# A change to a kernel

A Trainium2 kernel in raw Bass. Each change is traced through the code before it is run; then its result is given, and at the end why.

## The inputs

The reference program's inputs, by name, type and shape:

~~~text
x: float32 [3125, 256]
src: int32 [50000]
dst: int32 [50000]
L0_gnn_Wq: float32 [256, 256]
L0_gnn_Wk: float32 [256, 256]
L0_gnn_Wv: float32 [256, 256]
L0_gnn_O_w: float32 [256, 256]
L0_gnn_O_b: float32 [256]
L0_gnn_ln1_w: float32 [256]
L0_gnn_ln1_b: float32 [256]
L0_gnn_f1_w: float32 [256, 512]
L0_gnn_f1_b: float32 [512]
L0_gnn_f2_w: float32 [512, 256]
L0_gnn_f2_b: float32 [256]
L0_gnn_ln2_w: float32 [256]
L0_gnn_ln2_b: float32 [256]
L0_gnn_gru_w_ih: float32 [256, 768]
L0_gnn_gru_w_hh: float32 [256, 768]
L0_gnn_gru_b_ih: float32 [768]
L0_gnn_gru_b_hh: float32 [768]
L0_ffn_Wg: float32 [8, 256]
L0_ffn_bg: float32 [8]
L0_ffn_W1: float32 [8, 1024, 256]
L0_ffn_b1: float32 [8, 1024]
L0_ffn_W2: float32 [8, 256, 1024]
L0_ffn_b2: float32 [8, 256]
~~~

## The kernel

This version passes the check below. Parts that the changes do not touch are left out, as marked.

~~~python
import concourse.bass as bass
from concourse import mybir
from contextlib import ExitStack
F32 = mybir.dt.float32
I32 = mybir.dt.int32
U32 = mybir.dt.uint32
F32R = mybir.dt.float32r
ALU = mybir.AluOpType
ACT = mybir.ActivationFunctionType
AX = mybir.AxisListType
P = 128
NODES, EDGES, D = 3125, 50000, 256
HEADS = 8
DH = D // HEADS
TILES = -(-NODES // P)
NPAD = TILES * P
KC = D // P
SLOTS = 3
GE = 4
BATCHES = -(-EDGES // (SLOTS * GE * P))
GROUPS = BATCHES * SLOTS
COLS = GROUPS * GE
EPS = 1e-5
TILE_BITS = TILES.bit_length()
TILE_MAX = 1 << TILE_BITS
WINDOW = 2 * P
AT_MORE = SLOTS * TILE_BITS
BATCH_BITS = BATCHES.bit_length()
AHEAD = 2
X_LOADS = 5
PARTS = 2
PRODUCTS = ((0, 1), (1, 0), (0, 0))
# ... lines 33 to 39 stand in the diff
        psum = lambda name, shape: ctx.enter_context(nc.psum_tensor("attn_" + name, shape, F32))
        ident = keep["ident"]
        wqkv = sb("wqkv", [P, KC, 3 * D])
# ... lines 43 to 48 left out
        prob = sb("prob", [P, SLOTS, HEADS, HEADS])
# ... lines 50 to 57 left out
        qkv_ps = psum("qkv_ps", [P, SLOTS, 2, 512])
        x_loaded = [sem(f"x_loaded_{n}") for n in range(X_LOADS)]
        w_loaded, id_loaded = sem("w_loaded"), sem("id_loaded")
        var_ready, std_ready = sem("var_ready"), sem("std_ready")
        norm_ready, xnT_done, xnT_copied = sem("norm_ready"), sem("xnT_done"), sem("xnT_copied")
        qkv_done, qkv_copied = sem("qkv_done"), sem("qkv_copied")
        shifted, exped, prob_ready = sem("shifted"), sem("exped"), sem("prob_ready")
# ... lines 65 to 72 stand in the diff
                step(t, t, t)
            loops = TILES // SLOTS - 2
            with eng.Fori(0, loops) as k:
# ... lines 76 to 80 left out
        def _(sp):
            for n in range(X_LOADS):
                part = slice(n * X_TILES, (n + 1) * X_TILES)
                sp.dma_start(X[:, part, :], x_in[:, part, :]).then_inc(x_loaded[n], 16)
            sp.dma_start(ident[:, :], ins["ident"]).then_inc(id_loaded, 16)
            sp.dma_start(wqkv[:, :, :], w_in).then_inc(w_loaded, 16)
            sp.dma_start(keep["O_b"][:, :], ins["O_b"]).then_inc(bias_loaded, 16)
            def store(t, slot, n):
                sp.wait_ge(x1_ready, t + 1)
# ... lines 90 to 96 stand in the diff
            nc.vector.memset(keep["eps"][:, :], EPS)
            for n in range(X_LOADS):
                dve.wait_ge(x_loaded[n], 16)
                for t in range(n * X_TILES, (n + 1) * X_TILES):
                    nc.vector.bn_stats(stats[:, t, :], X[:, t, :])
# ... lines 102 to 108 left out
            def norm(t, slot, n):
# ... lines 110 to 112 left out
                nc.vector.tensor_scalar(xn[:, slot, :], X[:, bass.ds(t, 1), :].rearrange("p a d -> p (a d)"),
                                        moments[:, bass.ds(t, 1), 0:1].rearrange("p a d -> p (a d)"), rstd[:, bass.ds(t, 1)],
                                        ALU.subtract, ALU.mult).then_inc(norm_ready, 1)
            def step(t, slot, n):
# ... lines 117 to 121 left out
                shape = [P, HEADS, HEADS, DH]
# ... lines 123 to 133 left out
                nc.vector.tensor_tensor(s, s, bcast(greatest[:, :], 2, [P, HEADS, HEADS]), ALU.subtract).then_inc(shifted, 1)
            def normalize(t, slot):
# ... lines 136 to 140 left out
                nc.vector.tensor_tensor(prob[:, slot, :, :], prob[:, slot, :, :], bcast(total[:, :], 2, [P, HEADS, HEADS]),
                                        ALU.mult).then_inc(prob_ready, 1)
            norm(0, 0, 0)
            norm(1, 1, 1)
            over_tiles(dve, step)
            normalize(TILES - 1, (TILES - 1) % SLOTS)
# ... lines 147 to 158 stand in the diff
            def copy_qkv(t, slot, n):
                act.wait_ge(qkv_done, t + 1)
# ... lines 161 to 163 left out
                nc.scalar.activation(qkv[:, slot, 0:D], qkv_ps[:, slot, 0, 0:D], ACT.Copy, scale=float(DH) ** -0.5)
                nc.scalar.activation(qkv[:, slot, D:half], qkv_ps[:, slot, 0, D:half], ACT.Copy)
                nc.scalar.activation(qkv[:, slot, half:], qkv_ps[:, slot, 1, 0:half], ACT.Copy)
                act.drain().then_inc(qkv_copied, 1)
            def keep_x1(t):
                act.wait_ge(x1_summed, t + 1)
                nc.scalar.activation(X1[:, bass.ds(t, 1), :].rearrange("p a d -> p (a d)"), x1_ps[:, 0:D], ACT.Copy).then_inc(x1_ready, 1)
# ... lines 171 to 189 left out
        def _(pe):
            pe.wait_ge(id_loaded, 16)
            pe.wait_ge(w_loaded, 16)
            def transpose_xn(t, slot, n):
                pe.wait_ge(norm_ready, t + 1)
                if n:
                    pe.wait_ge(xnT_copied, t)
                for c in range(KC):
                    mm = nc.tensor.transpose(xnT_ps[:, c * P:(c + 1) * P], xn[:, slot, c * P:(c + 1) * P], ident[:, :])
                mm.then_inc(xnT_done, 1)
            def project(t, slot, n):
                pe.wait_ge(xnT_copied, t + 1)
                if n >= SLOTS:
                    pe.wait_ge(qkv_copied, t - SLOTS + 1)
                for half in range(2):
                    for c in range(KC):
                        mm = nc.tensor.matmul(qkv_ps[:, slot, half, 0:3 * D // 2], xnT[:, slot, c, :],
                                              wqkv[:, c, half * 3 * D // 2:(half + 1) * 3 * D // 2],
                                              start=(c == 0), stop=(c == KC - 1))
                mm.then_inc(qkv_done, 1)
            def sum_values(t, slot, n):
# ... lines 211 to 213 left out
                for g in range(HEADS):
                    mm = nc.tensor.matmul(x1_ps[:, 0:D], ident[:, :], vprod[:, slot, g, :], start=(g == 0), stop=(g == HEADS - 1))
                mm.then_inc(x1_summed, 1)
# ... lines 217 to 230 left out
        def _(pool):
            def keep_xn(t, slot, n):
                pool.wait_ge(norm_ready, t + 1)
                nc.gpsimd.tensor_tensor(tile_of(XN, t), xn[:, slot, :], keep["O_b"][:, :], ALU.add).then_inc(xn_kept, 1)
            pool.wait_ge(bias_loaded, 16)
            keep_xn(0, 0, 0)
            keep_xn(1, 1, 1)
            def step(t, slot, n):
                if n + 2 < TILES:
                    keep_xn(t + 2, (slot + 2) % SLOTS, n + 2)
                pool.wait_ge(prob_ready, t + 1)
                if n >= SLOTS:
                    pool.wait_ge(x1_summed, t - SLOTS + 1)
                shape = [P, HEADS, HEADS, DH]
                v = qkv[:, slot, 2 * D:3 * D].rearrange("p (g d) -> p g d", g=HEADS)
                nc.gpsimd.tensor_tensor(vprod[:, slot, :, :].rearrange("p g (h d) -> p g h d", h=HEADS),
                                        bcast(prob[:, slot, :, :].rearrange("p h g -> p g h"), 3, shape),
                                        bcast(v, 2, shape), ALU.mult).then_inc(vprod_ready, 1)
            over_tiles(pool, step)
# ... lines 250 to 252 left out
def load_kept(eng, names, ins, keep, loaded):
    for name, shape in names.items():
        whole = tuple(slice(None) for _ in shape)
        eng.dma_start(keep[name][whole], ins[name]).then_inc(loaded, 16)
    eng.wait_ge(loaded, 16 * len(names))
def pipeline(eng, count, slots, stages, warmup=0):
    span = max(lag for _, lag in stages)
    start = -(-(span + warmup + slots) // slots) * slots
    loops = (count - 1 - warmup - start) // slots
    def step(i, n):
        for work, lag in stages:
            if 0 <= n - lag < count:
                work(i - lag, (n - lag) % slots, n - lag)
    for i in range(start):
        step(i, i)
    with eng.Fori(0, loops) as k:
        for h in range(slots):
            step(k * slots + start + h, start + h)
    for i in range(start + loops * slots, count + span):
        step(i, i)
def tile_of(array, t):
    return array[:, bass.ds(t, 1), :].rearrange("p a d -> p (a d)")
def graph_phase(nc, X, XN, X1, S, x1_dram, ins, keep):
    FC = 2 * D // P
    with ExitStack() as ctx:
        sb = lambda name, shape, dt=F32: ctx.enter_context(nc.sbuf_tensor("graph_" + name, shape, dt))
        sem = lambda name: ctx.enter_context(nc.semaphore("graph_" + name))
        psum = lambda name, shape: ctx.enter_context(nc.psum_tensor("graph_" + name, shape, F32))
# ... lines 281 to 301 left out
        last = sb("last", [P, TILES])
        index = sb("index", [P, SLOTS, GE], I32)
        rows = sb("rows", [P, SLOTS, GE, D])
# ... lines 305 to 338 left out
        index_made, index_seen = sem("index_made"), sem("index_seen")
# ... lines 340 to 351 left out
        block = ctx.enter_context(nc.Block())
# ... lines 353 to 374 left out
                def part(k):
                    for work, lag in parts[k]:
                        if 0 <= n - lag < TILES:
                            work(i - lag, (n - lag) % SLOTS, n - lag)
# ... lines 379 to 400 left out
        def _(sp):
            sp.dma_start(dst[:, :], ins["dst"]).then_inc(dst_loaded, 16)
            sp.dma_start(src[:, :], ins["src"]).then_inc(src_loaded, 16)
            load_kept(sp, GNN_KEPT, ins, keep, kept_loaded)
        @block.gpsimd
        def _(pool):
            nc.gpsimd.iota(iota_w[:, :], [[1, WINDOW]], base=0, channel_multiplier=0, allow_small_or_imprecise_dtypes=True)
            nc.gpsimd.iota(iota_more[:, :], [[WINDOW, 1 + TILES // 2]], base=0, channel_multiplier=0, allow_small_or_imprecise_dtypes=True)
            pool.drain().then_inc(iota_made, 1)
            pool.wait_ge(ends_made, 1)
            nc.gpsimd.partition_all_reduce(ends_all[:, :, :].rearrange("p a g -> p (a g)"), ends[:, :, :].rearrange("p a g -> p (a g)"),
                                           P, bass.bass_isa.ReduceOp.max).then_inc(ends_reduced, 1)
            pool.wait_ge(src_loaded, 16)
            def gather(g, slot, n):
                if n >= SLOTS:
                    pool.wait_ge(group_summed, g - SLOTS + 1)
                nc.gpsimd.tensor_copy(index[:, slot, :], src[:, bass.ds(g * GE, GE)]).then_inc(index_made, 1)
                pool.wait_ge(index_made, g + 1)
                pool.sem_inc(index_seen, 1)
                for j in range(GE):
                    nc.gpsimd.indirect_dma_start(out=rows[:, slot, j, :], out_offset=None, in_=x1_dram,
                                                 in_offset=bass.IndirectOffsetOnAxis(ap=index[:, slot, j:j + 1].bitcast(U32), axis=0)).then_inc(rows_loaded[slot], 16)
            pipeline(pool, GROUPS, SLOTS, [(gather, 0)])
# ... lines 424 to 583 left out
        def _(act):
            def copy_attnT(t, slot, n):
# ... lines 586 to 588 left out
                nc.scalar.activation(attnT[:, :, :].rearrange("p c n -> p (c n)"), turned_ps[:, 0:D], ACT.Copy).then_inc(attnT_copied, 1)
# ... lines 590 to 592 left out
            def copy_h1T(t, slot, n):
# ... lines 594 to 596 left out
                nc.scalar.activation(h1T[:, slot, :, :].rearrange("p c n -> p (c n)"), turned_ps[:, 0:D], ACT.Copy).then_inc(h1T_copied, 1)
# ... lines 598 to 607 left out
            def copy_h2T(t, slot, n):
# ... lines 609 to 611 left out
                nc.scalar.activation(h2T[:, slot, :, :].rearrange("p c n -> p (c n)"), turned_ps[:, 0:D], ACT.Copy).then_inc(h2T_copied, 1)
# ... lines 613 to 627 left out
        def _(pe):
            def sum_window(slot, done):
# ... lines 630 to 633 left out
                mm.then_inc(done, 1)
# ... lines 635 to 638 left out
            def general(g, slot, b):
                _, more, before = unpack(pe, g)
                first_window(g, slot, b)
                with pe.If(more > 0):
                    with pe.Fori(0, more) as j:
                        pe.wait_ge(more_onehot, before + j + 1)
# ... lines 645 to 658 left out
            def transpose(source, made, done, user):
                def stage(t, slot, n):
                    whole = source[:, slot, :] if len(source.shape) == 3 else source
                    pe.wait_ge(made, t + 1)
                    turned_free(t, n, user)
                    for c in range(KC):
                        mm = nc.tensor.transpose(turned_ps[:, c * P:(c + 1) * P], whole[:, c * P:(c + 1) * P], ident[:, :])
                    mm.then_inc(done, 1)
# ... lines 667 to 672 left out
            def project(t, slot, n):
# ... lines 674 to 678 left out
                for c in range(KC):
                    mm = nc.tensor.matmul(out_ps[:, 0, :], attnT[:, c, :], keep["O_w"][:, c, :], start=(c == 0), stop=(c == KC - 1))
                mm.then_inc(attn_out_done, 1)
            def by_feature(ps, weights, chunks, first, hT, slot):
                for k in range(chunks):
                    for c in range(KC):
                        mm = nc.tensor.matmul(ps[:, k, :], weights[:, c, first + k * P:first + (k + 1) * P], hT[:, slot, c, :],
# ... lines 686 to 692 left out
            def down(t, slot, n):
# ... lines 694 to 698 left out
                for k in range(FC):
                    mm = nc.tensor.matmul(out_ps[:, 1, :], fT[:, slot, k, :], keep["f2_w"][:, k, :], start=(k == 0), stop=(k == FC - 1))
                mm.then_inc(f_out_done, 1)
# ... lines 702 to 714 left out
EXPERTS, HIDDEN, TOP = 8, 1024, 2
HC = HIDDEN // P
# ... lines 717 to 723 stand in the diff
    def __init__(self, nc, ctx, w1_in, w2_in):
        sb = lambda name, shape: ctx.enter_context(nc.sbuf_tensor(name, shape, F32))
# ... lines 726 to 751 stand in the diff
        psum = lambda name, shape: ctx.enter_context(nc.psum_tensor("route_" + name, shape, F32))
        ident, wg, bg = keep["ident"], keep["wg"], keep["bg"]
# ... lines 754 to 760 left out
        cand = sb("cand", [P, TILES, EXPERTS])
        chosen = sb("chosen", [P, TOP, TILES, EXPERTS])
        either = sb("either", [P, TILES, EXPERTS])
        best = sb("best", [P, TOP, TILES])
        top = sb("top", [P, TILES])
        ratio = sb("ratio", [P, TILES])
        scan = sb("scan", [P, 2, TILES, EXPERTS])
# ... lines 768 to 774 stand in the diff
        number = sb("number", [P, EXPERTS])
# ... lines 776 to 799 stand in the diff
                nc.vector.bn_stats(stats[:, t, :], X[:, t, :])
            dve.drain()
# ... lines 802 to 807 left out
            def norm(t, slot, n):
                if n >= SLOTS:
                    dve.wait_ge(xnT_copied, t - SLOTS + 1)
                nc.vector.tensor_scalar(xn[:, slot, :], tile_of(X, t), moments[:, bass.ds(t, 1), 0:1].rearrange("p a d -> p (a d)"),
                                        rstd[:, bass.ds(t, 1)], ALU.subtract, ALU.mult).then_inc(norm_made, 1)
# ... lines 813 to 837 left out
            nc.vector.tensor_tensor(ratio[:, :], best[:, 1, :], best[:, 0, :], ALU.subtract).then_inc(margin_made, 1)
# ... lines 839 to 869 left out
            nc.vector.tensor_copy(groups[:, EXPERTS:2 * EXPERTS], starts[:, now, :])
            nc.vector.tensor_scalar(starts[:, now, :], starts[:, now, :], float(SROWS), None, ALU.mult)
            dve.drain()
            nc.vector.tensor_tensor(rank[:, :, :], rank[:, :, :], bcast(starts[:, now, :], 1, full), ALU.add)
            dve.drain()
            for c in range(TOP):
                nc.vector.tensor_tensor(cand[:, :, :], rank[:, :, :], chosen[:, c, :, :], ALU.mult)
# ... lines 877 to 901 stand in the diff
            nc.scalar.activation(std[:, :], moments[:, :, 1:2].rearrange("p t a -> p (t a)"), ACT.Sqrt, bias=keep["eps"][:, 0:1]).then_inc(std_made, 1)
            def copy(t, slot, n):
                act.wait_ge(xnT_done, t + 1)
                if n >= SLOTS:
                    act.wait_ge(gate_done, t - SLOTS + 1)
                nc.scalar.activation(tile_of(XN, t), xn[:, slot, :], ACT.Copy)
                nc.scalar.activation(xnT[:, slot, :, :].rearrange("p c n -> p (c n)"), xnT_ps[:, 0:D], ACT.Copy).then_inc(xnT_copied, 1)
# ... lines 909 to 914 stand in the diff
                pe.wait_ge(norm_made, t + 1)
                if n:
                    pe.wait_ge(xnT_copied, t)
                for c in range(KC):
                    mm = nc.tensor.transpose(xnT_ps[:, c * P:(c + 1) * P], xn[:, slot, c * P:(c + 1) * P], ident[:, :])
                mm.then_inc(xnT_done, 1)
            def score(t, slot, n):
                pe.wait_ge(xnT_copied, t + 1)
                for c in range(KC):
                    mm = nc.tensor.matmul(gate_ps[:, bass.ds(t * EXPERTS, EXPERTS)], xnT[:, slot, c, :], wg[:, c, :], start=(c == 0), stop=(c == KC - 1))
                mm.then_inc(gate_done, 1)
            pe.wait_ge(kept_loaded, 16 * len(MOE_KEPT))
            pipeline(pe, TILES, SLOTS, [(transpose, 0), (score, 1)])
            pe.wait_ge(either_made, 1)
# ... lines 929 to 959 stand in the diff
        psum = lambda name, shape: ctx.enter_context(nc.psum_tensor("moe_" + name, shape, F32))
        ident, b1, b2 = keep["ident"], keep["b1"], keep["b2"]
        w1, w2 = weights.w1, weights.w2
        x = sb("x", [P, SG, D])
        xT = sb("xT", [P, PARTS, KC, SROWS])
        hT_whole = sb("hT_whole", [P, HC, SROWS])
        hT = sb("hT", [P, PARTS, HC, SROWS])
        y = sb("y", [P, SG, D])
        HB = 4
        h_ps = psum("h_ps", [P, HB, 512])
        xT_ps = psum("xT_ps", [P, KC, SROWS])
        y_ps = psum("y_ps", [P, SG, D])
# ... lines 972 to 978 stand in the diff
            count = eng.value_load(groups[0:1, bass.ds(e, 1)], min_val=1, max_val=MAX_SG)
# ... lines 980 to 1029 stand in the diff
                with pe.Fori(0, count) as j:
                    q = before + j
                    pe.wait_ge(xT_copied, q + 1)
                    for k in range(HC):
                        if k >= HB:
                            pe.wait_ge(h_made, q * HC + k - HB + 1)
                        for c in range(KC):
                            for a, b in PRODUCTS:
                                mm = nc.tensor.matmul(h_ps[:, k % HB, 0:SROWS], w1[:, slot, a, c, k * P:(k + 1) * P].bitcast(F32R), xT[:, b, c, :].bitcast(F32R),
                                                      start=(c == 0 and (a, b) == PRODUCTS[0]), stop=(c == KC - 1 and (a, b) == PRODUCTS[-1]))
                        mm.then_inc(h_done, 1)
                    transpose(q + 1)
                    for i in range(SG):
                        for k in range(HC):
                            if i == 0:
                                pe.wait_ge(h_split, q * HC + k + 1)
                            for a, b in PRODUCTS:
                                mm = nc.tensor.matmul(y_ps[:, i, :], hT[:, a, k, i * P:(i + 1) * P].bitcast(F32R), w2[:, slot, b, k, :].bitcast(F32R),
# ... lines 1048 to 1053 stand in the diff
        def _(act):
# ... lines 1055 to 1061 stand in the diff
                    for k in range(HC):
                        act.wait_ge(h_done, q * HC + k + 1)
                        nc.scalar.activation(hT_whole[:, k, :], h_ps[:, k % HB, 0:SROWS], ACT.Relu, bias=b1[:, bass.ds(e * HC + k, 1)]).then_inc(h_made, 1)
                    copy_xT(q + 1)
                    act.wait_ge(h_split, q * HC + HC)
            copy_xT(0)
            over_experts(act, expert)
        @block.vector
        def _(dve):
# ... lines 1071 to 1077 stand in the diff
                    for k in range(HC):
                        dve.wait_ge(h_made, q * HC + k + 1)
                        nc.vector.tensor_copy(hT[:, 0, k, :].bitcast(F32R), hT_whole[:, k, :])
                        dve.drain()
# ... lines 1082 to 1148 stand in the diff
        for name, shape in MOE_KEPT.items():
# ... lines 1150 to 1158 stand in the diff
           L0_ffn_W2, L0_ffn_b2):
    import numpy as np
    import concourse.bacc as bacc
    from concourse.bass_utils import run_bass_kernel_spmd as run
    def by_tile(a):
        return np.asarray(a).reshape(-1, P, a.shape[-1]).transpose(1, 0, 2)
# ... lines 1165 to 1186 left out
    ins = {name[3:]: nc.dram_tensor(name, a.shape, mybir.dt.from_np(a.dtype), kind="ExternalInput").ap() for name, a in arrays.items()}
    out = nc.dram_tensor("out", [NPAD, D], F32, kind="ExternalOutput").ap()
    build_program(nc, ins, out)
    result = run(nc, [arrays], core_ids=[0])
    return result.results[0]["out"][:NODES]
~~~

## The check

Each version is built for the chip and then run in the instruction-level simulator with its race detector on. The run must end, and the outputs must be finite and agree with the reference within bounds. A version can fail by a data race, a semaphore race, a deadlock, NaN or inf, wrong values, a read of memory that it has not written, or a refusal by the build. The simulator fills memory that was never written with NaN and refuses most reads of bytes that still belong to an earlier tile.

## Change 1, to the kernel above

~~~diff
--- before.py
+++ after.py
@@ -33,7 +33,7 @@
 X_TILES = TILES // X_LOADS
 def bcast(ap, axis, shape):
     return ap.unsqueeze(axis).broadcast_to(shape)
-def attention_phase(nc, X, XN, X1, S, x_in, w_in, x1_dram, xs_dram, ys_dram, ins, keep):
+def attention_phase(nc, X, XN, X1, S, x_in, w_in, x1_dram, y_dram, ins, keep):
     with ExitStack() as ctx:
         sb = lambda name, shape, dt=F32: ctx.enter_context(nc.sbuf_tensor("attn_" + name, shape, dt))
         sem = lambda name: ctx.enter_context(nc.semaphore("attn_" + name))
@@ -65,8 +65,7 @@
         vprod_ready, x1_ready, x1_stored = sem("vprod_ready"), sem("x1_ready"), sem("x1_stored")
         x1_summed = sem("x1_summed")
         bias_loaded, xn_kept = sem("bias_loaded"), sem("xn_kept")
-        s_cleared, slots_cleared = sem("s_cleared"), sem("slots_cleared")
-        fills = sum(-(-dram.shape[0] // P // TILES) for dram in (xs_dram, ys_dram))
+        s_cleared, padding_cleared = sem("s_cleared"), sem("padding_cleared")
         block = ctx.enter_context(nc.Block())
         def over_tiles(eng, step):
             for t in range(SLOTS):
@@ -90,7 +89,7 @@
                 sp.dma_start(x1_dram[bass.ds(t * P, P), :], X1[:, bass.ds(t, 1), :].rearrange("p a d -> p (a d)")).then_inc(x1_stored, 16)
             over_tiles(sp, store)
             sp.wait_ge(x1_stored, 16 * TILES)
-            sp.wait_ge(slots_cleared, 16 * fills)
+            sp.wait_ge(padding_cleared, 16 * TOP)
         @block.vector
         def _(dve):
             nc.vector.memset(S[:, :, :], 0.0).then_inc(s_cleared, 1)
@@ -147,12 +146,8 @@
         @block.scalar
         def _(act):
             act.wait_ge(s_cleared, 1)
-            for dram in (xs_dram, ys_dram):
-                per = dram.shape[0] // P
-                rows = dram.rearrange("(p r) d -> p r d", p=P)
-                for r in range(0, per, TILES):
-                    m = min(TILES, per - r)
-                    act.dma_start(rows[:, r:r + m, :], S[:, 0:m, :]).then_inc(slots_cleared, 16)
+            for c in range(TOP):
+                act.dma_start(y_dram[c * NPAD + NODES:(c + 1) * NPAD, :], S[0:NPAD - NODES, 0, :]).then_inc(padding_cleared, 16)
             def copy_xnT(t, slot, n):
                 act.wait_ge(xnT_done, t + 1)
                 nc.scalar.activation(xnT[:, slot, :, :].rearrange("p c n -> p (c n)"), xnT_ps[:, 0:D], ACT.Copy).then_inc(xnT_copied, 1)
@@ -717,7 +712,7 @@
 SG = 2
 SROWS = SG * P
 MAX_SG = (TOP * NODES + EXPERTS * SROWS) // SROWS
-SLOT_ROWS = MAX_SG * SROWS
+SLOT_TILES = MAX_SG * SG
 FAR = -3e38
 MOE_KEPT = dict(wg=[P, KC, EXPERTS], bg=[P, EXPERTS], b1=[P, EXPERTS * HC], b2=[P, EXPERTS, D])
 class Weights:
@@ -726,26 +721,22 @@
         self.nc, self.w1_in, self.w2_in = nc, w1_in, w2_in
         self.w1_whole, self.w2_whole = sb("w1_whole", [P, KC, HIDDEN]), sb("w2_whole", [P, HC, D])
         self.w1, self.w2 = sb("w1", [P, 2, PARTS, KC, HIDDEN]), sb("w2", [P, 2, PARTS, HC, D])
-        self.loaded, self.high_made, self.split_made, self.seen = [
-            ctx.enter_context(nc.semaphore(f"weights_{name}")) for name in ("loaded", "high_made", "split_made", "seen")]
-    def load(self, pool, e):
-        pool.dma_start(self.w1_whole[:, :, :], self.w1_in[bass.ds(e, 1), :, :, :].rearrange("a p c h -> p (a c) h")).then_inc(self.loaded, 16)
-        pool.dma_start(self.w2_whole[:, :, :], self.w2_in[bass.ds(e, 1), :, :, :].rearrange("a p c h -> p (a c) h")).then_inc(self.loaded, 16)
-    def split(self, pool, e, slot):
-        nc = self.nc
-        pool.wait_ge(self.loaded, e * 32 + 32)
-        pool.sem_inc(self.seen, 1)
+        self.loaded, self.high_made, self.split_made = [
+            ctx.enter_context(nc.semaphore(f"weights_{name}")) for name in ("loaded", "high_made", "split_made")]
+    def load(self, sp, e):
+        sp.dma_start(self.w1_whole[:, :, :], self.w1_in[bass.ds(e, 1), :, :, :].rearrange("a p c h -> p (a c) h")).then_inc(self.loaded, 16)
+        sp.dma_start(self.w2_whole[:, :, :], self.w2_in[bass.ds(e, 1), :, :, :].rearrange("a p c h -> p (a c) h")).then_inc(self.loaded, 16)
+    def make_high(self, act, e, slot):
+        act.wait_ge(self.loaded, e * 32 + 32)
         for whole, parts in ((self.w1_whole, self.w1), (self.w2_whole, self.w2)):
-            nc.gpsimd.tensor_copy(parts[:, slot, 0, :, :].bitcast(F32R), whole[:, :, :])
-        pool.drain().then_inc(self.high_made, 1)
-        pool.wait_ge(self.high_made, e + 1)
-        pool.sem_inc(self.seen, 1)
+            self.nc.scalar.activation(parts[:, slot, 0, :, :].bitcast(F32R), whole[:, :, :], ACT.Copy)
+        act.drain().then_inc(self.high_made, 1)
+    def make_rest(self, dve, e, slot):
+        dve.wait_ge(self.high_made, e + 1)
         for whole, parts in ((self.w1_whole, self.w1), (self.w2_whole, self.w2)):
-            nc.gpsimd.tensor_tensor(parts[:, slot, 1, :, :].bitcast(F32R), whole[:, :, :], parts[:, slot, 0, :, :], ALU.subtract)
-        pool.drain().then_inc(self.split_made, 1)
-        pool.wait_ge(self.split_made, e + 1)
-        pool.sem_inc(self.seen, 1)
-def route_phase(nc, X, XN, xs_dram, prob, place, groups, weights, ins, keep):
+            self.nc.vector.tensor_tensor(parts[:, slot, 1, :, :].bitcast(F32R), whole[:, :, :], parts[:, slot, 0, :, :], ALU.subtract)
+        dve.drain().then_inc(self.split_made, 1)
+def route_phase(nc, X, XN, xn_dram, prob, take, put, groups, weights, ins, keep):
     with ExitStack() as ctx:
         sb = lambda name, shape, dt=F32: ctx.enter_context(nc.sbuf_tensor("route_" + name, shape, dt))
         sem = lambda name: ctx.enter_context(nc.semaphore("route_" + name))
@@ -768,7 +759,17 @@
         rank = sb("rank", [P, TILES, EXPERTS])
         node = sb("node", [P, TILES])
         valid = sb("valid", [P, TILES])
-        spare = sb("spare", [P, TOP])
+        spare = sb("spare", [P, SLOT_TILES])
+        column = sb("column", [P, P])
+        place_i = sb("place_i", [P, TOP, TILES], I32)
+        slot_tile = sb("slot_tile", [P, TOP, TILES])
+        slot_row = sb("slot_row", [P, TOP, TILES])
+        token = sb("token", [P, TOP, TILES])
+        row_onehot = sb("row_onehot", [P, TOP, TILES, P])
+        token_at = sb("token_at", [P, TOP, TILES, SLOT_TILES])
+        used = sb("used", [P, SLOT_TILES])
+        from_row = sb("from_row", [P, SLOT_TILES])
+        to_row = sb("to_row", [P, SLOT_TILES])
         order = sb("order", [P, EXPERTS])
         below = sb("below", [P, P])
         ones = sb("ones", [P, P])
@@ -776,24 +777,30 @@
         number_i = sb("number_i", [P, EXPERTS], I32)
         starts = sb("starts", [P, 2, EXPERTS])
         place_f = sb("place_f", [P, TOP, TILES])
-        scatter_to = sb("scatter_to", [P, TILES, TOP], I32)
-        index = sb("index", [P, SLOTS, TOP], I32)
-        row = sb("row", [P, SLOTS, D])
         xnT_ps = psum("xnT_ps", [P, 512])
         gate_ps = psum("gate_ps", [P, 512])
         prefix_ps = psum("prefix_ps", [P, 512])
         count_ps = psum("count_ps", [P, 512])
+        slots_ps = psum("slots_ps", [P, 512])
         var_made, std_made, norm_made = sem("var_made"), sem("std_made"), sem("norm_made")
         xnT_done, xnT_copied, gate_done = sem("xnT_done"), sem("xnT_copied"), sem("gate_done")
         iotas_made, either_made, counted = sem("iotas_made"), sem("either_made"), sem("counted")
-        margin_made, ratio_made, place_made = sem("margin_made"), sem("ratio_made"), sem("place_made")
-        index_made, index_seen, row_made = sem("index_made"), sem("index_seen"), sem("row_made")
-        scattered = [sem(f"scattered_{s}") for s in range(SLOTS)]
+        margin_made, ratio_made = sem("margin_made"), sem("ratio_made")
+        onehots_made, slots_done, xn_stored = sem("onehots_made"), sem("slots_done"), sem("xn_stored")
         kept_loaded = sem("kept_loaded")
         block = ctx.enter_context(nc.Block())
         @block.sync
         def _(sp):
             load_kept(sp, MOE_KEPT, ins, keep, kept_loaded)
+            weights.load(sp, 0)
+            rows = xn_dram.rearrange("(t p) d -> p t d", p=P)
+            for n in range(X_LOADS):
+                part = slice(n * X_TILES, (n + 1) * X_TILES)
+                sp.wait_ge(xnT_copied, (n + 1) * X_TILES)
+                sp.dma_start(rows[:, part, :], XN[:, part, :]).then_inc(xn_stored, 16)
+            sp.wait_ge(weights.split_made, 1)
+            weights.load(sp, 1)
+            sp.wait_ge(xn_stored, 16 * X_LOADS)
         @block.vector
         def _(dve):
             for t in range(TILES):
@@ -877,25 +884,42 @@
                 dve.drain()
                 nc.vector.tensor_reduce(place_f[:, c, :], cand[:, :, :], AX.X, ALU.add)
                 dve.drain()
-            nc.vector.tensor_copy(place[:, :, :], place_f[:, :, :].rearrange("p c t -> p t c"))
-            nc.vector.tensor_scalar(valid[:, :], valid[:, :], -1.0, 1.0, ALU.mult, ALU.add)
-            dve.drain()
+            nc.vector.tensor_copy(place_i[:, :, :], place_f[:, :, :])
+            dve.drain()
+            nc.vector.tensor_scalar(place_i[:, :, :], place_i[:, :, :], P.bit_length() - 1, None, ALU.arith_shift_right)
+            dve.drain()
+            nc.vector.tensor_copy(slot_tile[:, :, :], place_i[:, :, :])
             for c in range(TOP):
-                nc.vector.scalar_tensor_tensor(place_f[:, c, :], valid[:, :], spare[:, c:c + 1], place_f[:, c, :], ALU.mult, ALU.add)
-            dve.drain()
-            nc.vector.tensor_copy(scatter_to[:, :, :], place_f[:, :, :].rearrange("p c t -> p t c"))
+                nc.vector.scalar_tensor_tensor(token[:, c, :], node[:, :], float(c * NPAD + 1), valid[:, :], ALU.add, ALU.mult)
+            dve.drain()
+            nc.vector.scalar_tensor_tensor(slot_row[:, :, :], slot_tile[:, :, :], -float(P), place_f[:, :, :], ALU.mult, ALU.add)
+            dve.drain()
+            for c in range(TOP):
+                nc.vector.tensor_tensor(row_onehot[:, c, :, :], bcast(column[:, :], 1, [P, TILES, P]), bcast(slot_row[:, c, :], 2, [P, TILES, P]), ALU.is_equal)
+                shape = [P, TILES, SLOT_TILES]
+                nc.vector.tensor_tensor(token_at[:, c, :, :], bcast(column[:, 0:SLOT_TILES], 1, shape), bcast(slot_tile[:, c, :], 2, shape), ALU.is_equal)
+                dve.drain()
+                nc.vector.tensor_tensor(token_at[:, c, :, :], token_at[:, c, :, :], bcast(token[:, c, :], 2, shape), ALU.mult)
+                dve.drain().then_inc(onehots_made, 1)
             dve.wait_ge(ratio_made, 1)
             nc.vector.tensor_scalar(top[:, :], ratio[:, :], 1.0, None, ALU.add)
-            dve.drain().then_inc(place_made, 1)
+            dve.drain()
             nc.vector.reciprocal(top[:, :], top[:, :])
             dve.drain()
             nc.vector.tensor_copy(prob[:, :, 0], top[:, :])
             nc.vector.tensor_tensor(prob[:, :, 1], top[:, :], ratio[:, :], ALU.mult)
-            def copy_row(t, slot, n):
-                if n >= SLOTS:
-                    dve.wait_ge(scattered[slot], 2 * 16 * (n // SLOTS) if isinstance(t, int) else (t - slot) // SLOTS * (2 * 16))
-                nc.vector.tensor_copy(row[:, slot, :], tile_of(XN, t)).then_inc(row_made, 1)
-            pipeline(dve, TILES, SLOTS, [(copy_row, 0)])
+            dve.wait_ge(slots_done, 1)
+            nc.vector.tensor_scalar(used[:, :], slots_ps[:, 0:SLOT_TILES], 0.0, None, ALU.is_gt)
+            nc.vector.scalar_tensor_tensor(to_row[:, :], slots_ps[:, 0:SLOT_TILES], -1.0, spare[:, :], ALU.add, ALU.subtract)
+            nc.vector.tensor_scalar(from_row[:, :], slots_ps[:, 0:SLOT_TILES], float(NPAD), -float(NPAD), ALU.is_gt, ALU.mult)
+            nc.vector.memset(take[:, SLOT_TILES:], 0)
+            dve.drain()
+            nc.vector.tensor_tensor(from_row[:, :], from_row[:, :], slots_ps[:, 0:SLOT_TILES], ALU.add)
+            nc.vector.tensor_tensor(to_row[:, :], to_row[:, :], used[:, :], ALU.mult)
+            dve.drain()
+            nc.vector.tensor_scalar(take[:, 0:SLOT_TILES], from_row[:, :], -1.0, 0.0, ALU.add, ALU.max)
+            nc.vector.tensor_tensor(put[:, :], to_row[:, :], spare[:, :], ALU.add)
+            weights.make_rest(dve, 0, 0)
         @block.scalar
         def _(act):
             act.wait_ge(var_made, 1)
@@ -909,6 +933,7 @@
             pipeline(act, TILES, SLOTS, [(copy, 0)])
             act.wait_ge(margin_made, 1)
             nc.scalar.activation(ratio[:, :], ratio[:, :], ACT.Exp).then_inc(ratio_made, 1)
+            weights.make_high(act, 0, 0)
         @block.tensor
         def _(pe):
             def transpose(t, slot, n):
@@ -929,31 +954,21 @@
             flat = either[:, :, :].rearrange("p t e -> p (t e)")
             nc.tensor.matmul(prefix_ps[:, 0:TILES * EXPERTS], below[:, :], flat, start=True, stop=True)
             nc.tensor.matmul(count_ps[:, 0:TILES * EXPERTS], ones[:, :], flat, start=True, stop=True).then_inc(counted, 1)
+            for c in range(TOP):
+                pe.wait_ge(onehots_made, c + 1)
+                for t in range(TILES):
+                    mm = nc.tensor.matmul(slots_ps[:, 0:SLOT_TILES], row_onehot[:, c, t, :], token_at[:, c, t, :],
+                                          start=(c == 0 and t == 0), stop=(c == TOP - 1 and t == TILES - 1))
+            mm.then_inc(slots_done, 1)
         @block.gpsimd
         def _(pool):
             f = dict(allow_small_or_imprecise_dtypes=True)
             nc.gpsimd.iota(node[:, :], [[P, TILES]], base=0, channel_multiplier=1, **f)
-            nc.gpsimd.iota(spare[:, :], [[P, TOP]], base=SLOT_ROWS, channel_multiplier=1, **f)
+            nc.gpsimd.iota(spare[:, :], [[0, MAX_SG], [P, SG]], base=TOP * NPAD, channel_multiplier=1, **f)
             nc.gpsimd.iota(order[:, :], [[-1, EXPERTS]], base=EXPERTS, channel_multiplier=0, **f)
+            nc.gpsimd.iota(column[:, :], [[1, P]], base=0, channel_multiplier=0, **f)
             nc.gpsimd.iota(below[:, :], [[1, P]], base=0, channel_multiplier=-1, **f).then_inc(iotas_made, 1)
-            weights.load(pool, 0)
-            weights.split(pool, 0, 0)
-            weights.load(pool, 1)
-            pool.wait_ge(place_made, 1)
-            def scatter(t, slot, n):
-                if n >= SLOTS:
-                    pool.wait_ge(scattered[slot], 2 * 16 * (n // SLOTS) if isinstance(t, int) else (t - slot) // SLOTS * (2 * 16))
-                nc.gpsimd.tensor_copy(index[:, slot, :], scatter_to[:, bass.ds(t, 1), :].rearrange("p a c -> p (a c)")).then_inc(index_made, 1)
-                pool.wait_ge(index_made, t + 1)
-                pool.wait_ge(row_made, t + 1)
-                pool.sem_inc(index_seen, 1)
-                for c in range(TOP):
-                    nc.gpsimd.indirect_dma_start(out=xs_dram, out_offset=bass.IndirectOffsetOnAxis(ap=index[:, slot, c:c + 1].bitcast(U32), axis=0),
-                                                 in_=row[:, slot, :], in_offset=None).then_inc(scattered[slot], 16)
-            pipeline(pool, TILES, SLOTS, [(scatter, 0)])
-            for s in range(SLOTS):
-                pool.wait_ge(scattered[s], 2 * 16 * len(range(s, TILES, SLOTS)))
-def expert_phase(nc, xs_dram, ys_dram, weights, groups, keep):
+def expert_phase(nc, xn_dram, y_dram, weights, take, put, groups, keep):
     with ExitStack() as ctx:
         sb = lambda name, shape, dt=F32: ctx.enter_context(nc.sbuf_tensor("moe_" + name, shape, dt))
         sem = lambda name: ctx.enter_context(nc.semaphore("moe_" + name))
@@ -972,7 +987,9 @@
         h_split, xT_high = sem("h_split"), sem("xT_high")
         x_loaded, xT_done, xT_copied = sem("x_loaded"), sem("xT_done"), sem("xT_copied")
         h_done, h_made, y_done, y_made, y_stored = sem("h_done"), sem("h_made"), sem("y_done"), sem("y_made"), sem("y_stored")
-        expert_done, weights_free = sem("expert_done"), sem("weights_free")
+        expert_done, take_made, put_made, y_free = sem("expert_done"), sem("take_made"), sem("put_made"), sem("y_free")
+        take_index = sb("take_index", [P, SG], I32)
+        put_index = sb("put_index", [P, SG], I32)
         weights_seen, ends_seen = sem("weights_seen"), sem("ends_seen")
         block = ctx.enter_context(nc.Block())
         def span(eng, e):
@@ -980,50 +997,54 @@
             before = eng.value_load(groups[0:1, bass.ds(e + EXPERTS, 1)], min_val=0, max_val=MAX_SG - 1)
             return count, before
         def over_experts(eng, body):
-            with eng.Fori(0, EXPERTS // 2) as k:
-                body(2 * k, 0)
-                body(2 * k + 1, 1)
+            with eng.Fori(0, EXPERTS // 2 - 1) as k:
+                body(2 * k, 0, True)
+                body(2 * k + 1, 1, True)
+            body(EXPERTS - 2, 0, True)
+            body(EXPERTS - 1, 1, False)
+        @block.sync
+        def _(sp):
+            with sp.Fori(2, EXPERTS) as e:
+                sp.wait_ge(weights.split_made, e)
+                weights.load(sp, e)
         @block.gpsimd
         def _(pool):
-            weights.split(pool, 1, 1)
-            weights.load(pool, 2)
-            def turn(e, slot):
-                pool.wait_ge(expert_done, e - 1)
-                pool.sem_inc(weights_free, 1)
-                weights.split(pool, e, slot)
-            with pool.Fori(1, EXPERTS // 2 - 1) as k:
-                for slot in range(2):
-                    turn(2 * k + slot, slot)
-                    weights.load(pool, 2 * k + slot + 1)
-            turn(EXPERTS - 2, 0)
-            weights.load(pool, EXPERTS - 1)
-            turn(EXPERTS - 1, 1)
-        @block.sync
-        def _(sp):
-            rows = lambda dram, q: dram[bass.ds(q * SROWS, SROWS), :].rearrange("(i p) d -> p i d", p=P)
-            last = EXPERTS - 1
-            count, before = span(sp, last)
-            sp.sem_inc(y_stored, 1)
-            sp.dma_start(x[:, :, :], rows(xs_dram, 0)).then_inc(x_loaded, 16)
-            with sp.Fori(0, before + count) as i:
+            def fetch(q):
+                nc.gpsimd.tensor_copy(take_index[:, :], take[:, bass.ds(q * SG, SG)]).then_inc(take_made, 1)
+                pool.wait_ge(take_made, q + 1)
+                pool.sem_inc(ends_seen, 1)
+                for i in range(SG):
+                    nc.gpsimd.indirect_dma_start(out=x[:, i, :], out_offset=None, in_=xn_dram,
+                                                 in_offset=bass.IndirectOffsetOnAxis(ap=take_index[:, i:i + 1].bitcast(U32), axis=0)).then_inc(x_loaded, 16)
+            def give(q):
+                nc.gpsimd.tensor_copy(put_index[:, :], put[:, bass.ds(q * SG, SG)]).then_inc(put_made, 1)
+                pool.wait_ge(put_made, q + 1)
+                pool.sem_inc(ends_seen, 1)
+                for i in range(SG):
+                    nc.gpsimd.indirect_dma_start(out=y_dram, out_offset=bass.IndirectOffsetOnAxis(ap=put_index[:, i:i + 1].bitcast(U32), axis=0),
+                                                 in_=y[:, i, :], in_offset=None).then_inc(y_stored, 16)
+            pool.sem_inc(y_free, 1)
+            count, before = span(pool, EXPERTS - 1)
+            fetch(0)
+            with pool.Fori(0, before + count) as i:
                 q = nc.s_assert_within(i, 0, MAX_SG - 1, skip_runtime_bounds_check_because="no routing fills more groups")
-                sp.wait_ge(xT_done, q + 1)
-                sp.dma_start(x[:, :, :], rows(xs_dram, q + 1)).then_inc(x_loaded, 16)
-                sp.wait_ge(y_made, q + 1)
-                sp.dma_start(rows(ys_dram, q), y[:, :, :]).then_inc(y_stored, 16)
-            sp.wait_ge(y_stored, (before + count) * 16 + 1)
-            sp.sem_inc(ends_seen, 1)
-            sp.wait_ge(x_loaded, (before + count) * 16 + 16)
-            sp.sem_inc(ends_seen, 1)
+                pool.wait_ge(xT_done, q + 1)
+                fetch(q + 1)
+                pool.wait_ge(y_made, q + 1)
+                give(q)
+                pool.wait_ge(y_stored, q * (16 * SG) + 16 * SG)
+                pool.sem_inc(y_free, 1)
+            pool.wait_ge(x_loaded, (before + count) * (16 * SG) + 16 * SG)
+            pool.sem_inc(ends_seen, 1)
         @block.tensor
         def _(pe):
             def transpose(q):
-                pe.wait_ge(x_loaded, q * 16 + 16)
+                pe.wait_ge(x_loaded, q * (16 * SG) + 16 * SG)
                 for c in range(KC):
                     for i in range(SG):
                         mm = nc.tensor.transpose(xT_ps[:, c, i * P:(i + 1) * P], x[:, i, c * P:(c + 1) * P], ident[:, :])
                 mm.then_inc(xT_done, 1)
-            def expert(e, slot):
+            def expert(e, slot, more):
                 count, before = span(pe, e)
                 pe.wait_ge(weights.split_made, e + 1)
                 pe.sem_inc(weights_seen, 1)
@@ -1048,6 +1069,7 @@
                                                       start=(k == 0 and (a, b) == PRODUCTS[0]), stop=(k == HC - 1 and (a, b) == PRODUCTS[-1]))
                     mm.then_inc(y_done, 1)
                 pe.drain().then_inc(expert_done, 1)
+            pe.sem_inc(expert_done, 1)
             transpose(0)
             over_experts(pe, expert)
         @block.scalar
@@ -1055,7 +1077,11 @@
             def copy_xT(q):
                 act.wait_ge(xT_done, q + 1)
                 nc.scalar.activation(xT[:, 0, :, :].bitcast(F32R), xT_ps[:, :, :], ACT.Copy).then_inc(xT_high, 1)
-            def expert(e, slot):
+            def expert(e, slot, more):
+                if more:
+                    act.wait_ge(expert_done, e + 1)
+                    act.sem_inc(weights_seen, 1)
+                    weights.make_high(act, e + 1, 1 - slot)
                 count, before = span(act, e)
                 with act.Fori(0, count) as j:
                     q = before + j
@@ -1071,7 +1097,9 @@
             def split_xT(q):
                 dve.wait_ge(xT_high, q + 1)
                 nc.vector.tensor_tensor(xT[:, 1, :, :].bitcast(F32R), xT_ps[:, :, :], xT[:, 0, :, :], ALU.subtract).then_inc(xT_copied, 1)
-            def expert(e, slot):
+            def expert(e, slot, more):
+                if more:
+                    weights.make_rest(dve, e + 1, 1 - slot)
                 count, before = span(dve, e)
                 with dve.Fori(0, count) as j:
                     q = before + j
@@ -1082,67 +1110,60 @@
                         nc.vector.tensor_tensor(hT[:, 1, k, :].bitcast(F32R), hT_whole[:, k, :], hT[:, 0, k, :], ALU.subtract).then_inc(h_split, 1)
                     split_xT(q + 1)
                     dve.wait_ge(y_done, q + 1)
-                    dve.wait_ge(y_stored, q * 16 + 1)
+                    dve.wait_ge(y_free, q + 1)
                     nc.vector.tensor_tensor(y[:, :, :], y_ps[:, :, :],
                                             b2[:, bass.ds(e, 1), :].broadcast_to([P, SG, D]), ALU.add).then_inc(y_made, 1)
             split_xT(0)
             over_experts(dve, expert)
-def combine_phase(nc, X, ys_dram, prob, place, out):
+def combine_phase(nc, X, y_dram, prob, out):
     with ExitStack() as ctx:
         sb = lambda name, shape, dt=F32: ctx.enter_context(nc.sbuf_tensor("sum_" + name, shape, dt))
         sem = lambda name: ctx.enter_context(nc.semaphore("sum_" + name))
-        index = sb("index", [P, SLOTS, TOP], I32)
-        y = sb("y", [P, SLOTS, TOP, D])
-        result = sb("result", [P, SLOTS, D])
-        index_made, index_seen = sem("index_made"), sem("index_seen")
-        y_loaded = [sem(f"y_loaded_{s}") for s in range(SLOTS)]
-        result_made, stored = sem("result_made"), [sem(f"stored_{s}") for s in range(SLOTS)]
+        y = sb("y", [P, TOP, TILES, D])
+        y_loaded = [sem(f"y_loaded_{n}") for n in range(X_LOADS)]
+        result_made, stored = sem("result_made"), sem("stored")
         block = ctx.enter_context(nc.Block())
-        @block.gpsimd
-        def _(pool):
-            def gather(t, slot, n):
-                if n >= SLOTS:
-                    pool.wait_ge(result_made, t - SLOTS + 1)
-                nc.gpsimd.tensor_copy(index[:, slot, :], place[:, bass.ds(t, 1), :].rearrange("p a c -> p (a c)")).then_inc(index_made, 1)
-                pool.wait_ge(index_made, t + 1)
-                pool.sem_inc(index_seen, 1)
-                for c in range(TOP):
-                    nc.gpsimd.indirect_dma_start(out=y[:, slot, c, :], out_offset=None, in_=ys_dram,
-                                                 in_offset=bass.IndirectOffsetOnAxis(ap=index[:, slot, c:c + 1].bitcast(U32), axis=0)).then_inc(y_loaded[slot], 16)
-            pipeline(pool, TILES, SLOTS, [(gather, 0)])
+        part = lambda n: slice(n * X_TILES, (n + 1) * X_TILES)
+        def load(eng, c):
+            rows = y_dram[c * NPAD:(c + 1) * NPAD, :].rearrange("(t p) d -> p t d", p=P)
+            for n in range(X_LOADS):
+                eng.dma_start(y[:, c, part(n), :], rows[:, part(n), :]).then_inc(y_loaded[n], 16)
+        @block.sync
+        def _(sp):
+            load(sp, 0)
+            rows = out.rearrange("(t p) d -> p t d", p=P)
+            for n in range(X_LOADS):
+                sp.wait_ge(result_made, n + 1)
+                sp.dma_start(rows[:, part(n), :], X[:, part(n), :]).then_inc(stored, 16)
+            sp.wait_ge(stored, 16 * X_LOADS)
+        @block.scalar
+        def _(act):
+            load(act, 1)
         @block.vector
         def _(dve):
-            def add(t, slot, n):
-                dve.wait_ge(y_loaded[slot], 2 * 16 * (n // SLOTS + 1) if isinstance(t, int) else (t - slot) // SLOTS * 32 + 32)
-                if n >= SLOTS:
-                    dve.wait_ge(stored[slot], 16 * (n // SLOTS) if isinstance(t, int) else (t - slot) // SLOTS * 16)
-                nc.vector.scalar_tensor_tensor(result[:, slot, :], y[:, slot, 0, :], prob[:, bass.ds(t, 1), 0:1].rearrange("p a c -> p (a c)"), tile_of(X, t), ALU.mult, ALU.add)
-                dve.drain()
-                nc.vector.scalar_tensor_tensor(result[:, slot, :], y[:, slot, 1, :], prob[:, bass.ds(t, 1), 1:2].rearrange("p a c -> p (a c)"), result[:, slot, :], ALU.mult, ALU.add).then_inc(result_made, 1)
-            pipeline(dve, TILES, SLOTS, [(add, 0)])
-        @block.sync
-        def _(sp):
-            def store(t, slot, n):
-                sp.wait_ge(result_made, t + 1)
-                sp.dma_start(out[bass.ds(t * P, P), :], result[:, slot, :]).then_inc(stored[slot], 16)
-            pipeline(sp, TILES, SLOTS, [(store, 0)])
-            for s in range(SLOTS):
-                sp.wait_ge(stored[s], 16 * len(range(s, TILES, SLOTS)))
+            for n in range(X_LOADS):
+                dve.wait_ge(y_loaded[n], 16 * TOP)
+                for c in range(TOP):
+                    for t in range(n * X_TILES, (n + 1) * X_TILES):
+                        nc.vector.scalar_tensor_tensor(X[:, t, :], y[:, c, t, :], prob[:, t, c:c + 1], X[:, t, :], ALU.mult, ALU.add)
+                    dve.drain()
+                dve.drain().then_inc(result_made, 1)
 def build_program(nc, ins, out):
     x1_dram = nc.dram_tensor("x1_rows", [NPAD, D], F32).ap()
-    xs_dram = nc.dram_tensor("slot_inputs", [SLOT_ROWS + TOP * P, D], F32).ap()
-    ys_dram = nc.dram_tensor("slot_outputs", [SLOT_ROWS, D], F32).ap()
+    xn_dram = nc.dram_tensor("xn_rows", [NPAD, D], F32).ap()
+    y_dram = nc.dram_tensor("y_rows", [TOP * NPAD + SG * P, D], F32).ap()
     with ExitStack() as ctx:
         sb = lambda name, shape, dt=F32: ctx.enter_context(nc.sbuf_tensor(name, shape, dt))
         X, XN = sb("X", [P, TILES, D]), sb("XN", [P, TILES, D])
         prob = sb("prob", [P, TILES, TOP])
-        place = sb("place", [P, TILES, TOP], I32)
+        take = sb("take", [P, SLOT_TILES + SG], I32)
+        put = sb("put", [P, SLOT_TILES], I32)
         groups = sb("groups", [P, 2 * EXPERTS], I32)
         keep = dict(ident=sb("ident", [P, P]), eps=sb("eps", [P, 1]), O_b=sb("O_b", [P, D]))
         with ExitStack() as gnn:
             X1 = gnn.enter_context(nc.sbuf_tensor("X1", [P, TILES, D], F32))
             S = gnn.enter_context(nc.sbuf_tensor("S", [P, TILES + 1, D], F32))
-            attention_phase(nc, X, XN, X1, S, ins["x"], ins["w_qkv"], x1_dram, xs_dram, ys_dram, ins, keep)
+            attention_phase(nc, X, XN, X1, S, ins["x"], ins["w_qkv"], x1_dram, y_dram, ins, keep)
             for name, shape in GNN_KEPT.items():
                 keep[name] = gnn.enter_context(nc.sbuf_tensor(name, shape, F32))
             graph_phase(nc, X, XN, X1, S, x1_dram, ins, keep)
@@ -1150,9 +1171,9 @@
             keep[name] = sb(name, shape)
         with ExitStack() as moe:
             weights = Weights(nc, moe, ins["w1"], ins["w2"])
-            route_phase(nc, X, XN, xs_dram, prob, place, groups, weights, ins, keep)
-            expert_phase(nc, xs_dram, ys_dram, weights, groups, keep)
-        combine_phase(nc, X, ys_dram, prob, place, out)
+            route_phase(nc, X, XN, xn_dram, prob, take, put, groups, weights, ins, keep)
+            expert_phase(nc, xn_dram, y_dram, weights, take, put, groups, keep)
+        combine_phase(nc, X, y_dram, prob, out)
 def kernel(x, src, dst, L0_gnn_Wq, L0_gnn_Wk, L0_gnn_Wv, L0_gnn_O_w, L0_gnn_O_b, L0_gnn_ln1_w, L0_gnn_ln1_b,
            L0_gnn_f1_w, L0_gnn_f1_b, L0_gnn_f2_w, L0_gnn_f2_b, L0_gnn_ln2_w, L0_gnn_ln2_b, L0_gnn_gru_w_ih,
            L0_gnn_gru_w_hh, L0_gnn_gru_b_ih, L0_gnn_gru_b_hh, L0_ffn_Wg, L0_ffn_bg, L0_ffn_W1, L0_ffn_b1,
~~~

### Trace

1. Hunks in order.
   - Attention: `padding_cleared` replaces `slots_cleared`; two DMAs from `S[0:75, 0, :]` fill rows of `y_dram`.
   - `Weights`: loads move to SP, the high part to ACT and the rest to DVE; semaphore `seen` goes.
   - Route: new buffers `column`, `place_i`, `row_onehot`, `token_at`, `used`, `from_row`, `to_row`; a fifth PSUM bank `slots_ps`; the scatter goes, and SP stores `XN` to `xn_dram`.
   - Route DVE and PE: slot tables `take` and `put` come from one-hot matmuls.
   - Expert: Pool gathers `x` and scatters `y`; `y_free` is new; ACT and DVE prepare the weights of e+1.
   - Combine: whole-`y` loads on two queues, with `X` updated in place.
   - Build: `xn_dram`, `y_dram`, `take`, `put`.

2. Constants. TILES = 25, NPAD = 3200, MAX_SG = (6250 + 2048) // 256 = 32 and SLOT_TILES = 64. `y_dram` has 6400 + 256 = 6656 rows. `take` is [P, 66].

3. Space in route. `X` and `XN` take 51200 bytes, the weights 8192 + 8192 + 32768 + 32768 = 81920, MOE_KEPT 8544, and the kept items with `take`, `put`, `prob` and `groups` about 2.3 KB. That is about 144 KB. The large additions are `row_onehot`, 2·25·128·4 = 25600, and `token_at`, 12800. `xn` and `xnT` (3 KB each by their use) and the small arrays come to roughly 20 KB. The sum is about 203,000 bytes, while the Trainium skill's SBUF page gives roughly 208 KiB (212,992). Some declarations are left out, but the margin is about 10 KB. Five PSUM banks of eight fit. In combine, `y` takes 51200 after the weights are freed.

4. Padding rows. Would combine read unwritten rows? It reads `y_dram[c*NPAD:(c+1)*NPAD]`. Rows 3125..3199 and 6325..6399 are never targets of valid tokens. The DMA on ACT writes exactly `c * NPAD + NODES:(c + 1) * NPAD`, after `s_cleared`, and SP waits `padding_cleared` 32 before the phase ends, so a later rewrite of `S` cannot interfere. Covered.

5. Tokens. `place_i` is shifted right by `P.bit_length() - 1` = 7, giving the tile; `slot_row` is place − 128·tile, with drains between. `token` is (node + c·3200 + 1)·valid. The old code turned `valid` into its complement before multiplying by `spare`, so here it is 1 on real nodes. Token values are 1..3125 and 3201..6325, and 0 for padding, so a padding node adds zero wherever its place points. `node`, `spare` and `column` are all issued before the iota that increments `iotas_made`; the DVE wait on that semaphore lies in left-out lines, but it must precede the uses of `order` and `below`-era tables. Since every Q7 core runs its instructions in order and the increment needs all eight cores, that increment covers the earlier iotas too.

6. Slot matmul. `row_onehot[:, c, t, :]` is [128, 128] and `token_at[:, c, t, :]` is [128, 64], so the output is row by slot tile. `start` holds only at c = t = 0, the only group in that bank, and `stop` at the end. PE waits `onehots_made` 1 then 2; each increment sits on a drain after both tables of that c. Each output has at most one nonzero term, an integer below 6400, so the sum is exact. All 64 columns are written by the first matmul.

7. Index arithmetic. For slot value 3201: `from_row` = −3200 + 3201 = 1, minus 1 is 0, node 0. `to_row` = 3200 − spare, times 1, plus spare = 3200. For an empty slot: take is max(−1, 0) = 0 and put is spare. Each VectorE instruction there has at most one PSUM input, which is legal. Drains separate the dependent steps. `take[:, 64:]` is zeroed.

8. Duplicate scatter indices. The Trainium skill's DMA page says indices must be unique within one scatter. Spare is 6400 + p + 128·i through `[[0, MAX_SG], [P, SG]]`, giving 6400..6655: distinct across p and across the two DMAs of a group. Different groups reuse those rows, but `pool.wait_ge(y_stored, q * (16 * SG) + 16 * SG)` separates them. Valid rows occur once overall.

9. `xn_dram`. SP waits `xnT_copied` 5, 10, ..., 25 and stores five tiles. ACT writes `tile_of(XN, t)` just before the activation that increments `xnT_copied`. Is the earlier write covered? The Trainium skill describes ScalarE as strict FIFO, and the increment fires at completion of the later instruction. SP then waits `xn_stored` 80, all five DMAs, before the gathers of the next block.

10. Weights. SP loads 0 (`loaded` 32); ACT waits 32 and drains into `high_made` 1; DVE drains into `split_made` 1; SP loads 1 (64). In expert, SP at e = 2 waits `split_made` 2, meaning expert 1's staging has been read by both engines. At e = 7 it waits 7. ACT at expert e waits `expert_done >= e + 1`; PE adds one at the start, so this means experts up to e−1 are finished, and e−1 was the last user of slot 1−slot. Trip e = 0 needs 1, met at once; e = 3 needs 4, experts 0..2; e = 6 prepares 7; e = 7 has `more` False. The loop covers 0..5, then 6 and 7.

11. Can that order hang? ACT makes the high part of e+1 before serving group one of e. It waits for PE to end e−1, whose last products need `h_split`, which DVE produces before its own `make_rest(e + 1)`. The next `xT` copy occurs at the end of the previous group. The load of e+1 waits for `split_made` e+1, already met by the preceding expert's preparation. No cycle appears.

12. Pool loop. `fetch(0)` raises `x_loaded` to 32; PE waits q·32 + 32. At q the Pool waits `xT_done` q+1, which implies the previous gathers landed, so `x` and `take_index` are free. The last fetch is at most q+1 = 32, columns 64..65 of 66. `give(q)` follows `y_made`; `put_index` is free since `y_stored` was awaited in full. `y_free` starts at 1, and DVE waits q+1: q = 0 passes, q = 1 needs the first store. The final wait is (total)·32 + 32, matching total+1 fetches. Both DMAs sharing a semaphore are waited in full, heeding the page's warning on partial counts.

13. Combine. `y_loaded[n]` receives 16 from SP and 16 from ACT; the only wait is 32, which needs both. The c = 1 update of `X[:, t, :]` follows a drain after c = 0. The store follows `result_made` n+1, placed on a drain. SP waits 80.

14. Operands. `make_high` writes SBUF as F32R on ACT, as `copy_xT` already does in this block; `make_rest` has two SBUF inputs at partition 0. The integer shift on `place_i` and the two-dimension iota are forms whose builder rules are not printed; their element counts agree.

15. Weighing. No fault was found. The riskiest new access is the overwriting of weight slot 1−slot by ACT while PE works on expert e; `act.wait_ge(expert_done, e + 1)` with PE's leading increment closes it. Remaining doubt lies in builder acceptance of the iota and shift, and in space. The forecast is a pass.

Verdict before the run: it passes the check (chance of passing: 82 in 100).

### Result

The version passed the check.

## Why change 1 passed

A near version failed with a data race:

~~~text
RaceCondition: Single-core race (core 0)
WRITE(y_rows) without proper synchronization with prior op WRITE(y_rows) that updates moe_y_stored to 336, but this WRITE only waited on moe_y_stored >= 320. Both are SDMA packets (numbered per (queue, engine) ring, over the whole run, in the order their producers registered them): prior is packet #440 on SWDGE queue 0 (qPoolDynamic) engine 0; current is packet #441 on SWDGE queue 0 (qPoolDynamic) engine 0: same ring (engine 0), but no packet from #440 up to (not including) #441 carries DMB or WB, and a bit on the later packet itself orders nothing before it. Remedy: DMB or WB on the earlier p [cut]
[cut]
~~~

From that version to this one:

~~~diff
--- before.py
+++ after.py
@@ -760,5 +760,5 @@
         node = sb("node", [P, TILES])
         valid = sb("valid", [P, TILES])
-        spare = sb("spare", [P, 1])
+        spare = sb("spare", [P, SLOT_TILES])
         column = sb("column", [P, P])
         place_i = sb("place_i", [P, TOP, TILES], I32)
@@ -911,5 +911,5 @@
             dve.wait_ge(slots_done, 1)
             nc.vector.tensor_scalar(used[:, :], slots_ps[:, 0:SLOT_TILES], 0.0, None, ALU.is_gt)
-            nc.vector.tensor_scalar(to_row[:, :], slots_ps[:, 0:SLOT_TILES], -1.0, spare[:, 0:1], ALU.add, ALU.subtract)
+            nc.vector.scalar_tensor_tensor(to_row[:, :], slots_ps[:, 0:SLOT_TILES], -1.0, spare[:, :], ALU.add, ALU.subtract)
             nc.vector.tensor_scalar(from_row[:, :], slots_ps[:, 0:SLOT_TILES], float(NPAD), -float(NPAD), ALU.is_gt, ALU.mult)
             nc.vector.memset(take[:, SLOT_TILES:], 0)
@@ -919,5 +919,5 @@
             dve.drain()
             nc.vector.tensor_scalar(take[:, 0:SLOT_TILES], from_row[:, :], -1.0, 0.0, ALU.add, ALU.max)
-            nc.vector.tensor_scalar(put[:, :], to_row[:, :], spare[:, 0:1], None, ALU.add)
+            nc.vector.tensor_tensor(put[:, :], to_row[:, :], spare[:, :], ALU.add)
             weights.make_rest(dve, 0, 0)
         @block.scalar
@@ -965,5 +965,5 @@
             f = dict(allow_small_or_imprecise_dtypes=True)
             nc.gpsimd.iota(node[:, :], [[P, TILES]], base=0, channel_multiplier=1, **f)
-            nc.gpsimd.iota(spare[:, :], [[1, 1]], base=TOP * NPAD, channel_multiplier=1, **f)
+            nc.gpsimd.iota(spare[:, :], [[0, MAX_SG], [P, SG]], base=TOP * NPAD, channel_multiplier=1, **f)
             nc.gpsimd.iota(order[:, :], [[-1, EXPERTS]], base=EXPERTS, channel_multiplier=0, **f)
             nc.gpsimd.iota(column[:, :], [[1, P]], base=0, channel_multiplier=0, **f)
@@ -1152,5 +1152,5 @@
     x1_dram = nc.dram_tensor("x1_rows", [NPAD, D], F32).ap()
     xn_dram = nc.dram_tensor("xn_rows", [NPAD, D], F32).ap()
-    y_dram = nc.dram_tensor("y_rows", [TOP * NPAD + P, D], F32).ap()
+    y_dram = nc.dram_tensor("y_rows", [TOP * NPAD + SG * P, D], F32).ap()
     with ExitStack() as ctx:
         sb = lambda name, shape, dt=F32: ctx.enter_context(nc.sbuf_tensor(name, shape, dt))
~~~

The deciding place is the spare rows used by empty slots. `give(q)` starts SG = 2 scatters, and no wait stands between them. `nc.gpsimd.iota(spare[:, :], [[0, MAX_SG], [P, SG]], base=TOP * NPAD, ...)` gives an empty slot row 6400 + p + 128·i: 6400..6527 for i = 0 and 6528..6655 for i = 1. `SG * P` extra rows in `y_dram` hold them. Later groups reuse the rows only after `pool.wait_ge(y_stored, q * (16 * SG) + 16 * SG)`.

The near version had `spare` as [P, 1] and only P extra rows, so both scatters sent an empty slot in partition p to row 6400 + p. Its message fits: waited 320 is 10·32, ten whole groups, and 336 is one more scatter. The message does not name the pair, but by these counts it is i = 0 and i = 1 of q = 10: after the scatter that raises `y_stored` to 336, only the second scatter of that group starts before the wait for 352. The rule comes from the message and from the DMA page of the Trainium skill: two DMAs are not ordered by sharing a ring, and the ordering a kernel author has is the completion semaphore.

Combine reads `y_dram` only below row 6400, so the clash touched rows that nothing reads; a chip run of it was not run.

The trace in hindsight. The forecast was right. Step 8 decided it: it computed 6400..6655, distinct within a group, and named the `y_stored` wait that separates groups. 

Step 15 called the weight-slot overwrite the riskiest access, while the near version failed at the scatter that step 8 had closed.

Step 5 rested on a left-out DVE wait for `iotas_made`, step 3 on sizes partly left out, and step 9 took ScalarE's FIFO as covering the earlier `XN` write. The result settles that the builder accepts the two-dimension iota and the integer shift and that space suffices; for step 9 it shows only that the simulator raised nothing.

To carry over. When a change turns plain stores into indirect scatters with dummy rows for empty slots, check that scatters with no semaphore wait or explicit Pool drain between them never share a dummy row, even one that nobody reads.
